# A change to a kernel

A Trainium2 kernel in raw Bass. Each change is traced through the code before it is run; then its result is given, and at the end why.

## The inputs

The reference program's inputs, by name, type and shape:

~~~text
x: float32 [8, 100, 512]
ctx_1024: float32 [8, 722, 512]
L0_attn_Wi: float32 [512, 512]
L0_attn_bi: float32 [512]
L0_attn_Wg: float32 [512, 512]
L0_attn_bg: float32 [512]
L0_attn_Wo: float32 [512, 512]
L0_attn_bo: float32 [512]
L0_xattn_gamma_media: float32 [512]
L0_xattn_beta_media: float32 [512]
L0_xattn_gamma_lat: float32 [512]
L0_xattn_beta_lat: float32 [512]
L0_xattn_Wq: float32 [512, 1024]
L0_xattn_bq: float32 [1024]
L0_xattn_Wkv: float32 [512, 2048]
L0_xattn_bkv: float32 [2048]
L0_xattn_Wo: float32 [1024, 512]
L0_xattn_bo: float32 [512]
L0_ffn_Wr: float32 [512, 8]
L0_ffn_br: float32 [8]
L0_ffn_W1: float32 [8, 512, 2048]
L0_ffn_W2: float32 [8, 2048, 512]
~~~

## The kernel

This version passes the check below. Parts that the changes do not touch are left out, as marked.

~~~python
from contextlib import ExitStack
import numpy as np
import concourse.bass as bass
from concourse import mybir
from concourse.alu_op_type import AluOpType as ALU
F32 = mybir.dt.float32
F32R = mybir.dt.float32r
I32 = mybir.dt.int32
ACT = mybir.ActivationFunctionType
AX = mybir.AxisListType.X
B, T, D = 8, 100, 512
MEDIA = 722
HEADS, DH = 8, 128
INNER = HEADS * DH
FFN, E = 2048, 8
P = 128
ND = D // P
NTOK = B * T
EPS = 1e-5
HALF = 4
HT = HALF * T
MC = -(-MEDIA // P)
KC = MC + 1
# ... lines 24 to 27 left out
KLAST = KEYS - (KC - 1) * P
DUP = P // 2
assert 0 < LAT0 < T and KLAST <= DUP
SH = [412, KEYS - 412]
ROWS = HEADS * T
RT = -(-ROWS // P)
RLAST = ROWS - (RT - 1) * P
# ... lines 35 to 37 left out
NOV = NTOK // TILE
NSLOT = E + NOV + 2
# ... lines 40 to 44 left out
NREC = 2 + E
# ... lines 46 to 59 left out
class Chain:
    def __init__(self, eng, sem):
        self.eng, self.sem, self.n, self.turn, self.per = eng, sem, 0, None, 0
    def add(self, ins):
        ins.then_inc(self.sem, 1)
        self.n += 1
        return ins
    def join(self):
        v = self.n if self.turn is None else self.turn * self.per + self.n
        self.eng.wait_ge(self.sem, v)
# ... lines 70 to 79 left out
        self.banks, self.read, self.begin, self.n, self.turn, self.per = banks, read, begin, 0, 0, 0
# ... lines 81 to 94 left out
class Memory:
# ... lines 96 to 109 left out
    def over(self, other, name, shape, dtype=F32, skip=0):
        at = self.where(other) + skip * 4
        return self.nc.alloc_sbuf_tensor_at(name, shape, dtype, offset=at)
def build(nc, a, out):
    mem = Memory(nc)
    ctx = ExitStack()
    def sem(name):
        return ctx.enter_context(nc.semaphore(name))
    bank = [ctx.enter_context(nc.psum_tensor(f"bank{k}", [P, 512], F32)) for k in range(8)]
# ... lines 119 to 125 left out
    d_tok = dram("scr_tokens", (NTOK + 1, D))
# ... lines 127 to 133 left out
    wr = mem("wr", [P, ND, E])
    raw_at = mem.at
    raw = mem("raw", [P, KC, D])
# ... lines 137 to 142 stand in the diff
    eid = mem("eid", [P, B, E])
    ones8 = mem("ones8", [P, E])
    inner = mem("inner", [P, E, B])
    sizes = mem("sizes", [P, NOV])
    tokv = mem("tokv", [P, B])
    iota = mem("iota", [P, P])
    before = mem("before", [P, P])
    ones = mem("ones", [P, P])
# ... lines 151 to 153 left out
    wv_l = mem.over(wv, "wv_l", [P, ND, INNER], F32R)
    qf = mem("qf", [P, HEADS, ND, T])
    base_b = base + 6 * ND * D * 4
    mem.at = base_b
# ... lines 158 to 171 left out
    zf = mem("zf", [P, HEADS, ND, T])
# ... lines 173 to 175 left out
    mvx = mem("mvx", [P, 2])
# ... lines 177 to 181 left out
    wo_h = mem.over(qf, "wo_h", [P, HEADS, D], F32R)
    wo = mem.over(xt_h, "wo", [P, HEADS, D])
    wo_l = mem.over(xt_h, "wo_l", [P, HEADS, D], F32R)
    zn = HALF * ND * T
    z_at = [(raw, 0), (raw, zn), (xt_h, HEADS * D), (qt_h, 0), (xn_h, 2 * HEADS * HT)]
    zr = [mem.over(t, f"zr{k}", [P, HALF, ND, T], skip=n) for k, (t, n) in enumerate(z_at)]
    z_l = [mem.over(t, f"z_l{k}", [P, HALF, ND, T], F32R, skip=n) for k, (t, n) in enumerate(z_at)]
    z_h = [mem.over(qt_h, f"z_h{k}", [P, HALF, ND, T], F32R, skip=(k + 1) * zn) for k in range(3)]
# ... lines 190 to 197 stand in the diff
    w3.append(mem("w3_2", [P, ND, D]))
    w3_h.append(mem("w3_h2", [P, ND, D], F32R))
    w3_l = [mem.over(w3[k], f"w3_l{k}", [P, ND, D], F32R) for k in range(3)]
    wk = mem.over(w3[0], "wk", [P, HEADS, D])
    wk_l = mem.over(w3[0], "wk_l", [P, HEADS, D], F32R)
    wk_h = mem.over(w3_h[0], "wk_h", [P, HEADS, D], F32R)
# ... lines 204 to 206 left out
    hs = mem("hs", [P, ND, NTOK])
    hs_h = mem("hs_h", [P, ND, NTOK], F32R)
    hs_l = mem.over(hs, "hs_l", [P, ND, NTOK], F32R)
    boa = mem.over(hs_h, "boa", [P, D])
    st = [mem.over(hs_h, f"st{k}", [P, HALF, ND, T], skip=k * HALF * ND * T) for k in range(2)]
    st += [mem.over(w3[2], f"st{k}", [P, HALF, ND, T], skip=(k - 2) * HALF * ND * T) for k in (2, 3)]
    st.append(mem.over(xh, "st4", [P, HALF, ND, T], skip=B * D - HALF * ND * T))
# ... lines 214 to 244 left out
    mem.at = base
    home = [mem.at + k * 4 * FC * 4 for k in range(16)]
    wsh, wsl = [], []
    for k, (high, low) in enumerate([(0, 1), (2, 3), (8, 13), (14, 15), (4, 5), (6, 7), (9, 10), (11, 12)]):
        mem.at = home[high]
        wsh.append(mem(f"wsh{k}", [P, 4, FC], F32R))
        mem.at = home[low]
        wsl.append(mem(f"wsl{k}", [P, 4, FC], F32R))
    assert home[-1] + 4 * FC * 4 <= mem.where(pt_h[0])
    stage = [mem.over(pt_h[0], f"stage{k}", [P, 4, FC], skip=k * 4 * FC) for k in range(4)]
    mem.at = mem.where(zf)
# ... lines 256 to 260 left out
    ohp = mem.over(x1b[0], "ohp", [P, B, P])
    mem.at = raw_at
    gat = mem("gat", [P, D])
    x3g = mem("x3g", [P, D])
    x2g = mem("x2g", [P, D])
    yo = mem("yo", [P, D])
    hid = [mem(f"hid{k}", [P, FC]) for k in range(2)]
    assert mem.at <= mem.where(mvr)
    mem.at = tables_at
    cur = mem("cur", [P, 4])
    pg = mem("pg", [P, 1])
    idx = mem("idx", [P, NSLOT], I32)
    sm = mem("sm", [P, NSLOT, 4])
    idc = mem("idc", [P, 2], I32)
    ctl = mem("ctl", [P, 2, E], I32)
    lmx = mem("lmx", [P, B])
    eq = mem("eq", [P, B, E])
    kmx = mem("kmx", [P, B])
# ... lines 279 to 281 left out
    pin = mem("pin", [P, B])
# ... lines 283 to 286 left out
    ovc = mem("ovc", [P, E])
    upto = mem("upto", [P, E, B])
# ... lines 289 to 299 stand in the diff
    s_ca, s_wq, s_cc, s_zout = sem("s_ca"), sem("s_wq"), sem("s_cc"), sem("s_zout")
    s_dve, s_act, s_pool = sem("s_dve"), sem("s_act"), sem("s_pool")
    s_mva, s_rsa, s_xha, s_tpa, s_tea = sem("s_mva"), sem("s_rsa"), sem("s_xha"), sem("s_tpa"), sem("s_tea")
    s_wa, s_wah, s_wal, s_tha, s_hsh, s_hsl = (sem(n) for n in ("s_wa", "s_wah", "s_wal", "s_tha", "s_hsh", "s_hsl"))
    s_lnout, s_bkm, s_padq, s_padp = sem("s_lnout"), sem("s_bkm"), sem("s_padq"), sem("s_padp")
    s_wkh, s_wkl, s_qah, s_qal, s_qd = sem("s_wkh"), sem("s_wkl"), sem("s_qah"), sem("s_qal"), sem("s_qd")
    s_ugp, s_ugs, s_hsc, s_xr = sem("s_ugp"), sem("s_ugs"), sem("s_hsc"), sem("s_xr")
    s_op, s_x1, s_lnr, s_x1r = sem("s_op"), sem("s_x1"), sem("s_lnr"), sem("s_x1r")
    s_tpl, s_tel, s_qp, s_qe, s_out_a = sem("s_tpl"), sem("s_tel"), sem("s_qp"), sem("s_qe"), sem("s_out_a")
    s_qout = [sem(f"s_qout{k}") for k in range(5)]
    s_apart = sem("s_apart")
    s_rawz, s_lat = sem("s_rawz"), sem("s_lat")
    s_cp, s_ce, s_cout = sem("s_cp"), sem("s_ce"), sem("s_cout")
    s_raw = [sem("s_raw0"), sem("s_raw1")]
    s_mvr, s_rsr, s_ln = (sem(n) for n in ("s_mvr", "s_rsr", "s_ln"))
    s_qb, s_cq, s_cqfree, s_zd = (sem(n) for n in ("s_qb", "s_cq", "s_cqfree", "s_zd"))
    s_wvd, s_wvh, s_wvl, s_wod, s_woh, s_wol = (sem(n) for n in (
        "s_wvd", "s_wvh", "s_wvl", "s_wod", "s_woh", "s_wol"))
    s_zl = [sem(f"s_zl{k}") for k in range(5)]
    s_zh, s_zlo, s_vp, s_oth, s_otl, s_yd, s_x2 = (sem(n) for n in (
        "s_zh", "s_zlo", "s_vp", "s_oth", "s_otl", "s_yd", "s_x2"))
    s_x1l, s_x2out = [sem("s_x1l0"), sem("s_x1l1")], [sem("s_x2out0"), sem("s_x2out1")]
    s_tb, s_zb = sem("s_tb"), sem("s_zb")
    s_tread, s_zread = [sem("s_tread0"), sem("s_tread1")], [sem("s_zread0"), sem("s_zread1")]
# ... lines 324 to 333 stand in the diff
        "s_gat", "s_gfree", "s_x3g", "s_xtp", "s_xth", "s_xtl"))
    s_hp, s_gelu, s_htp, s_hth, s_htl, s_yp, s_yo, s_out, s_yofree = (sem(n) for n in (
        "s_hp", "s_gelu", "s_htp", "s_hth", "s_htl", "s_yp", "s_yo", "s_out", "s_yofree"))
    def bc(vec, n, parts=P):
        return vec.rearrange("(o n) -> o n", o=1).broadcast_to([parts, n])
    plan = [("S", 3), ("N", 2), ("PT", 1), ("S", 4), ("N", 3), ("B+", 0), ("Z", (0, 0)), ("PT", 2), ("N", 4), ("B+",
            1), ("S", 5), ("L+", 0), ("Z", (0, 1)), ("PT", 3), ("Z", (0, 2)), ("L+", 1), ("Z", (0, 3)), ("S", 6),
# ... lines 341 to 346 left out
    for what, k in plan:
        if what in ("T+", "Q+", "S+", "N+", "PT+"):
# ... lines 349 to 356 left out
    splits = {("Z", (0, 1)): [("WV", 0)], ("Z", (0, 2)): [("WV", 1)], ("Z", (0, 3)): [("WV", 2)],
              ("Z", (1, 0)): [("WV", 3)],
              ("PT", 6): [("U", 0)], ("Z", (2, 0)): [("U", 1), ("WO", 0)], ("Z", (2, 1)): [("U", 2), ("WO", 1)],
              ("Z", (2, 2)): [("WO", 2), ("WO", 3)]}
# ... lines 361 to 375 stand in the diff
    def rings():
        return Ring(tbank, s_tread, 0), Ring(zbank, s_zread, 1)
# ... lines 378 to 386 left out
        for what, k in events:
# ... lines 388 to 412 left out
        last = half * (HEADS + HEADS * ND) + HEADS + h * ND + ND - 1
# ... lines 414 to 421 left out
    def slots(eng, body, chain=None, per=0):
        eng.wait_ge(s_ctl, 1)
# ... lines 424 to 454 left out
    with ctx:
        block = ctx.enter_context(nc.Block())
        @block.sync
        def _(sp):
# ... lines 459 to 521 left out
            for half in range(2):
# ... lines 523 to 539 left out
                if not half:
# ... lines 541 to 547 left out
                    sp.dma_start(d_tok[NTOK:NTOK + 1, :], pr[0][0:1, 0:D]).then_inc(s_zout, 16)
# ... lines 549 to 552 left out
            sp.sem_inc(s_zd, 16)
# ... lines 554 to 558 left out
            def write_z(b):
                for k in range(2):
                    sp.wait_ge(s_zread[k], b * (ZB_USES // 2) + ZB_USES // 2 + 1)
                sp.dma_start(d_z[b], zf[:].rearrange("p h c t -> p (h c t)")).then_inc(s_zd, 16)
# ... lines 563 to 580 left out
            def finish(b):
                sp.wait_ge(s_x2, b + 1)
                sp.dma_start(d_tok[b * T:(b + 1) * T, :], x2b[b % 2][0:T, :]).then_inc(s_x2out[b % 2], 16)
# ... lines 584 to 631 left out
            sp.wait_ge(s_gat, 16)
# ... lines 633 to 635 left out
        def _(pool):
            ch = Chain(pool, s_pool)
            pool.memset(raw[:], 0.0).then_inc(s_rawz, 1)
            def inv_std(dst, var, n, parts, made, at, done, scale=0.0, plus=EPS):
# ... lines 640 to 648 left out
                pool.sem_inc(done, 1)
            def apart():
                pool.sem_inc(s_apart, 1)
# ... lines 652 to 654 left out
            for g in range(2):
                bs = slice(HALF * g, HALF * g + HALF)
# ... lines 657 to 662 left out
            def residuals(bs):
                pool.wait_ge(s_lnr, bs[-1] + 1)
                for b in bs:
                    pool.tensor_tensor(xin[0:T, b, :], xin[0:T, b, :], box[0:T, :], ALU.add).then_inc(s_x1r, 1)
                pool.wait_ge(s_x1r, bs[-1] + 1)
            for n, (what, g) in enumerate(stds):
                bs = slice(2 * g, 2 * g + 2)
# ... lines 670 to 674 left out
            def router_std(b):
                pool.wait_ge(s_mvx, b + 1)
                apart()
                ch.add(pool.tensor_copy(rec[0:T, b + 1, 0:1], mvx[0:T, 0:1]))
                ch.add(pool.tensor_scalar(rsx[0:T, 0:1], mvx[0:T, 1:2], EPS, 0.0, ALU.add, ALU.add))
                ch.join()
                ch.add(pool.tensor_tensor(rec[0:T, b + 1, 1:2], rsx[0:T, 0:1], phalf[0:T, 0:1], ALU.pow))
                ch.join()
                pool.sem_inc(s_rsx, 1)
# ... lines 684 to 691 left out
            pool.wait_ge(s_idx, 1)
            for k in range(2):
                pool.wait_ge(s_x2out[k], 16 * B // 2)
            pool.sem_inc(s_yofree, 1)
# ... lines 696 to 707 stand in the diff
                pool.wait_ge(s_yo, n + 2)
                apart()
                pool.indirect_dma_start(
                    out=out, out_offset=bass.IndirectOffsetOnAxis(ap=idc[:, 1:2], axis=0),
                    in_=yo[:], in_offset=None, bounds_check=NTOK - 1, oob_is_err=False).then_inc(s_out, 16)
                gather(n + 2)
                pool.wait_ge(s_out, n * 16 + 16)
                pool.sem_inc(s_yofree, 1)
# ... lines 716 to 718 left out
            pool.wait_ge(s_gat, last_slot * 16 + 48)
        @block.tensor
        def _(pe):
            def keep_running(dest, rows, n):
                for _ in range(n):
                    pe.matmul(dest[:], rows[:, 0:P], rows, start=True, stop=True)
# ... lines 725 to 775 left out
            def project(half, u, run):
# ... lines 777 to 788 left out
                for h in range(HEADS):
                    pe.wait_ge(s_wkl, h // 4 + 1)
                    pe.wait_ge(s_qal, half * HEADS + h + 1)
                    for dc in range(ND):
                        free_unit(pe, u - 4)
                        part = (slice(None), h, slice(dc * P, (dc + 1) * P))
# ... lines 795 to 814 left out
            def apart():
                pe.sem_inc(s_apart, 1)
            def run(b, events):
                for what, k in events:
# ... lines 819 to 867 left out
                    elif what == "Z":
# ... lines 869 to 877 left out
                        d = slice(dc * P, (dc + 1) * P)
# ... lines 879 to 884 left out
                    elif what == "D":
                        tb.all_read(pe)
                        tb.take()
                        pe.sem_inc(s_tb, 1)
            def finish(events):
                for what, k in events:
                    b = k
                    if what == "V":
                        half, h = divmod(k, HEADS)
                        if k == 0:
# ... lines 895 to 900 stand in the diff
                            pe, bank[k % 4][:, 0:HT].rearrange("p (b t) -> p b t", b=HALF),
                            [((wv_h[:, c, h * P:(h + 1) * P], wv_l[:, c, h * P:(h + 1) * P]),
                              (z_h[k % 3][:, :, c, :], z_l[k % 5][:, :, c, :])) for c in range(ND)], True, True
                            ).then_inc(s_vp, 1)
                    elif what == "Y":
                        half = b // HALF
                        cols = slice((b % HALF) * T, (b % HALF + 1) * T)
# ... lines 908 to 910 left out
                        else:
                            pe.wait_ge(s_x2, b - 1)
                        for h in range(HEADS):
                            pe.wait_ge(s_otl, half * HEADS + h + 1)
                            last = split_products(pe, zbank[b % 2][0:T, :],
# ... lines 916 to 936 stand in the diff
                tb.at(b, TB_USES, TB0)
                zb.at(b, ZB_USES, 0)
# ... lines 939 to 941 left out
            keep_running(bank[0], w3_h[2][:, 0, :], 3)
            latents(range(2, HALF))
            keep_running(bank[0], w3_h[2][:, 0, :], 4)
            queries(run)
            for s in s_zread:
                pe.sem_inc(s, 1)
            run(0, rest)
            pe.wait_ge(s_ce, 2)
# ... lines 950 to 968 stand in the diff
                    last = pe.transpose(bank[4][:, c * P:(c + 1) * P], x3g[:, c * P:(c + 1) * P], ident[:])
                last.then_inc(s_xtp, 1)
            def slot(n, e, last):
                for what, k in slot_plan:
                    if what == "X":
                        tokens(n + 1)
                    elif what == "M":
# ... lines 976 to 981 left out
                        split_products(
                            pe, bank[k % 2][:],
                            [((xg_h[:, c, :], xg_l[:, c, :]), (wsh[q][:, c, :], wsl[q][:, c, :]))
                             for c in range(ND)], True, True).then_inc(s_hp, 1)
                    elif what == "H":
# ... lines 987 to 991 left out
                    elif what == "O":
# ... lines 993 to 997 left out
                        last = split_products(
                            pe, bank[6][:],
                            [((ht_h[k % 2][:, c, :], ht_l[k % 2][:, c, :]),
# ... lines 1001 to 1007 stand in the diff
            def high_weight(k):
                act.wait_ge((s_w3 + [s_wq, s_wq])[k], 16)
                act.copy(weights_a(k, w3_h, wq_h), weights_a(k, w3, wq)).then_inc(s_wah, 1)
            for b in range(B):
# ... lines 1012 to 1014 left out
                act.copy(xa_h[:, :, b * T:(b + 1) * T], bank[b][:, 0:ND * T].rearrange("p (c t) -> p c t", c=ND)
# ... lines 1016 to 1019 left out
            def gates(e):
                if e >= 2:
                    act.wait_ge(s_hsc, e - 1)
                for w, dst in enumerate((ug, gg)):
                    for half in range(2):
                        n = 4 * e + 2 * w + half
                        act.wait_ge(s_ugp, n + 1)
                        act.activation(dst[e % 2][:, half * HT:(half + 1) * HT], bank[n % 4][:, 0:HT],
                                       (ACT.Identity, ACT.Sigmoid)[w], bias=ab[:, w, e:e + 1]).then_inc(s_ugs, 1)
            def high_states(e):
# ... lines 1030 to 1032 left out
                act.copy(hs_h[:, e, :], hs[:, e, :]).then_inc(s_hsh, 1)
# ... lines 1034 to 1041 left out
            for k in range(2):
                act.wait_ge(s_wk, 16)
                act.copy(wk_h[:, 4 * k:4 * k + 4, :], wk[:, 4 * k:4 * k + 4, :]).then_inc(s_wkh, 1)
# ... lines 1045 to 1050 left out
            def run(b, events):
                for what, k in events:
# ... lines 1053 to 1058 left out
                    elif what == "X":
                        if k < KC - 1:
                            act.copy(xn_h[:, k, :], raw[:, k, :]).then_inc(s_xnh, 1)
                        else:
                            act.copy(xn_h[0:DUP, k, :], raw[0:DUP, k, :])
                            act.copy(xn_l[:, k, :], raw[:, k, :]).then_inc(s_xnh, 1)
# ... lines 1065 to 1076 left out
                    elif what in "SE":
# ... lines 1078 to 1085 left out
                        o, tail = 4 * (k % 2), SH[1] - KLAST
# ... lines 1087 to 1117 left out
                    elif what == "WV":
                        act.wait_ge(s_wvd, 16)
                        act.copy(wv_h[:, k, :], wv[:, k, :]).then_inc(s_wvh, 1)
                    elif what == "WO":
                        act.wait_ge(s_wod, 16)
                        act.wait_ge(s_qread, B * 3 * ND)
                        act.copy(wo_h[:, 2 * k:2 * k + 2, :], wo[:, 2 * k:2 * k + 2, :]).then_inc(s_woh, 1)
                    elif what == "U":
                        high_unit(k)
            def high_unit(j):
# ... lines 1128 to 1130 left out
                act.copy(z_h[j % 3][:], zr[j % 5][:]).then_inc(s_zh, 1)
            def high_weights(e, q):
                act.wait_ge(s_w[q % 4], e * 32 + 16 * (q // 4) + 16)
                act.copy(wsh[q][:], stage[q % 4][:]).then_inc(s_wh, 1)
            def finish(events):
                for what, k in events:
                    if what == "V":
# ... lines 1138 to 1141 left out
                        act.activation(ot_h[:, h, :], bank[k % 4][:, 0:HT], ACT.Identity, bias=bv[:, h:h + 1]
                                       ).then_inc(s_oth, 1)
                    elif what == "U":
# ... lines 1145 to 1152 stand in the diff
            def batch(b, events):
                tb.at(b, TB_USES, TB0)
                zb.at(b, ZB_USES, 0)
# ... lines 1156 to 1158 left out
            for u, (what, half, h, dc) in enumerate(q_units):
# ... lines 1160 to 1167 left out
                elif by_act[u]:
# ... lines 1169 to 1174 left out
                    act.activation(st[k][:, :, dc, :], bank[u % 4][:, 0:HT].rearrange("p (b t) -> p b t", b=HALF),
                                   ACT.Identity, scale=float(DH) ** -0.5).then_inc(s_qe, 1)
# ... lines 1177 to 1180 left out
                if (what, h, dc) == ("k", HEADS - 1, ND - 1):
                    act.wait_ge(s_cp, half + 1)
                    act.activation(c8[0:HEADS, half, :], zbank[half][0:HEADS, 0:HT], ACT.Identity,
                                   scale=float(DH) ** -0.5).then_inc(s_ce, 1)
# ... lines 1185 to 1192 left out
            def tokens(n):
                act.wait_ge(s_xtp, n + 1)
                act.copy(xg_h[:], bank[4][:].rearrange("p (c t) -> p c t", c=ND)).then_inc(s_xth, 1)
            def slot(n, e, last):
                for what, k in slot_plan:
# ... lines 1198 to 1204 left out
                    elif what == "M":
                        act.wait_ge(s_hp, n * NF + k + 1)
                        act.activation(hid[k % 2][:], bank[k % 2][:], ACT.Gelu).then_inc(s_gelu, 1)
                    elif what == "H":
                        act.wait_ge(s_htp, n * NF + k + 1)
                        act.copy(ht_h[k % 2][:], bank[2 + k % 2][:].rearrange("p (c t) -> p c t", c=4)
# ... lines 1211 to 1217 stand in the diff
            tokens(0)
            slots(act, slot)
        @block.vector
        def _(dve):
# ... lines 1222 to 1226 left out
            def tally(s):
                ch.join()
                dve.sem_inc(s, 1)
            def rows_stats(turn, part):
                dve.wait_ge(s_raw[part], turn * 16 * (1 + part) + 16 * (1 + part))
                for c in range(part * MC // 2, (part + 1) * MC // 2):
# ... lines 1233 to 1237 left out
                dve.sem_inc(s_apart, 1)
# ... lines 1239 to 1242 left out
            def rows_norm(turn, part):
# ... lines 1244 to 1251 left out
                for c in chunks:
                    r = MLAST if c == MC - 1 else P
                    dve.scalar_tensor_tensor(raw[0:r, c, :], raw[0:r, c, :], rsr[0:r, c:c + 1], bm[0:r, :],
                                             ALU.mult, ALU.add).then_inc(s_ln, 1)
# ... lines 1256 to 1260 left out
            def low_rows(b, n, src, done):
                dve.wait_ge(s_tha, n + 1)
                part = (slice(None), slice(None), slice(b * T, (b + 1) * T))
# ... lines 1264 to 1277 left out
            def first_norm(half):
                dve.wait_ge(s_rsa, half + 1)
                for b in range(half * HALF, half * HALF + HALF):
                    dve.tensor_scalar(xh[0:T, b, :], xin[0:T, b, :], mva[0:T, 0, b, 0:1], rsa[0:T, 0, b:b + 1],
                                      ALU.subtract, ALU.mult).then_inc(s_xha, 1)
# ... lines 1283 to 1300 left out
            for e in range(ND):
# ... lines 1302 to 1308 left out
                dve.tensor_tensor_scan(hs[:, e, :], g[:], u[:], 0.0, ALU.mult, ALU.add).then_inc(s_hsc, 1)
# ... lines 1310 to 1320 left out
            for what, g in norms:
                bs = range(2 * g, 2 * g + 2)
                if what == "A":
                    for b in bs:
# ... lines 1325 to 1328 left out
                        dve.sem_inc(s_x1, 1)
# ... lines 1330 to 1334 left out
                    if g == 3:
                        for k in range(2):
                            dve.wait_ge(s_wkh, k + 1)
                            part = (slice(None), slice(4 * k, 4 * k + 4), slice(None))
                            low(wk_l[part], wk[part], wk_h[part]).then_inc(s_wkl, 1)
                elif what == "C":
                    dve.wait_ge(s_rsa, stds.index(("A", g)) + 3)
# ... lines 1342 to 1345 left out
                    for b in bs:
                        dve.scalar_tensor_tensor(xh[0:T, b, :], xh[0:T, b, :], rsa[0:T, 1, b:b + 1], bl[0:T, :],
                                                 ALU.mult, ALU.add).then_inc(s_lnr, 1)
# ... lines 1349 to 1365 left out
            def low_weights(e, q):
                dve.wait_ge(s_wh, e * NW + q + 1)
                low(wsl[q][:], stage[q % 4][:], wsh[q][:]).then_inc(s_wl, 1)
            def run(b, events):
                for what, k in events:
# ... lines 1371 to 1388 left out
                    elif what == "S":
# ... lines 1390 to 1393 left out
                        else:
                            for half in range(2):
                                dve.wait_ge(s_slc, b * 2 + half + 1)
                                part = (slice(0, RLAST), slice(0, SH[half]))
# ... lines 1398 to 1417 left out
                    elif what == "PT":
# ... lines 1419 to 1421 left out
                        for chunks in (range(0, 4), range(4, KC)):
# ... lines 1423 to 1425 left out
                            part = (slice(None), slice(chunks[0], chunks[0] + n), slice(col, col + r))
                            low(pt_l[w % 2][part], t[:, 0:n * P].rearrange("p (c q) -> p c q", c=n)[:, :, 0:r],
                                pt_h[w % 2][part]).then_inc(read, 1)
                    elif what == "Z":
                        zb.take()
                    elif what == "D":
                        _, read, n = tb.take()
                        dve.wait_ge(s_tb, n)
                        dve.sem_inc(read, 1)
# ... lines 1435 to 1437 left out
                    elif what == "WO":
                        dve.wait_ge(s_woh, k + 1)
                        part = (slice(None), slice(2 * k, 2 * k + 2), slice(None))
                        low(wo_l[part], wo[part], wo_h[part]).then_inc(s_wol, 1)
                    elif what == "U":
                        low_unit(k)
                    elif what == "X":
                        dve.wait_ge(s_xnh, b * KC + k + 1)
                        part = (slice(DUP if k == KC - 1 else 0, P), k, slice(None))
                        low(xn_l[part], raw[part], (xn_l if k == KC - 1 else xn_h)[part]).then_inc(s_xnl, 1)
                    elif what == "B":
                        rows_stats(b, k)
                    elif what == "L":
# ... lines 1451 to 1454 left out
            def finish(events):
                for what, k in events:
                    b = k
                    if what == "V":
                        dve.wait_ge(s_oth, k + 1)
                        h = k % HEADS
                        dve.scalar_tensor_tensor(ot_l[:, h, :], bank[k % 4][:, 0:HT], bv[:, h:h + 1],
                                                 ot_h[:, h, :].bitcast(F32), ALU.add, ALU.subtract).then_inc(s_otl, 1)
                    elif what == "U":
                        low_unit(k)
                    elif what == "A":
                        dve.wait_ge(s_yd, b + 1)
# ... lines 1467 to 1491 stand in the diff
            def batch(b, events):
                tb.at(b, TB_USES, TB0)
# ... lines 1494 to 1496 left out
            for u, (what, half, h, dc) in enumerate(q_units):
                if what == "q" and half:
                    low_queries(half, h)
                if (what, half, h) == ("q", 1, HEADS - 1):
# ... lines 1501 to 1504 left out
                    tally(s_padq)
                elif what == "k":
                    k, uses = stage_of(half, h)
                    if not by_act[u]:
# ... lines 1509 to 1513 left out
                        dve.tensor_scalar(st[k][:, :, dc, :], bank[u % 4][:, 0:HT].rearrange("p (b t) -> p b t", b=HALF),
                                          float(DH) ** -0.5, None, ALU.mult).then_inc(s_qd, 1)
                    if dc == ND - 1:
                        run(0, early.get((half, h), []))
                        if not half and h >= HALF:
                            low_rows(h, B + h, tbank[h % 2], s_tel)
            dve.wait_ge(s_cp, 2)
            ch.add(dve.memset(xn_h[DUP:P, KC - 1, :].bitcast(F32), 0.0))
            tally(s_padp)
            run(0, rest)
            batches(dve, batch, ch, DVE_B)
            finish(tail)
            t = slice(0, T)
            be = "p b e -> p (b e)"
            lg = rec[t, 1:B + 1, 2:NREC]
            ch.add(dve.reduce_max(lmx[t, :], lg, AX))
            tally(s_lm)
            ch.add(dve.tensor_tensor(eq[t], lg, lmx[t].unsqueeze(2).broadcast_to([T, B, E]), ALU.is_ge))
            ch.join()
            ch.add(dve.tensor_tensor(eq[t].rearrange(be), eq[t].rearrange(be), desc[t].rearrange(be), ALU.mult))
            ch.join()
            ch.add(dve.reduce_max(kmx[t, :], eq[t], AX))
# ... lines 1536 to 1541 stand in the diff
            ch.join()
            ch.add(dve.tensor_tensor(tmp[t], bank[0][t, 0:B * E].rearrange("p (b e) -> p b e", e=E),
                                     upto[t].rearrange("p e b -> p b e"), ALU.add))
            ch.add(dve.tensor_tensor(cmp_[:], upto[:, :, B - 1].unsqueeze(1).broadcast_to([P, NOV, E]),
                                     sizes[:].unsqueeze(2).broadcast_to([P, NOV, E]), ALU.is_gt))
            ch.join()
            ch.add(dve.tensor_tensor(tmp[t], tmp[t], oh[t], ALU.mult))
# ... lines 1549 to 1552 left out
            ch.add(dve.tensor_tensor(cmr[t], rank[t].unsqueeze(1).broadcast_to([T, NOV, B]),
                                     sizes[t].unsqueeze(2).broadcast_to([T, NOV, B]), ALU.is_ge))
            ch.join()
            ch.add(dve.reduce_sum(jt[t, :], cmr[t].rearrange("p j b -> p b j"), AX))
            ch.add(dve.tensor_tensor_scan(ove[:], ones8[:], ovc[:], 0.0, ALU.mult, ALU.add))
            ch.join()
            ch.add(dve.tensor_tensor(ovb[:], ove[:], ovc[:], ALU.subtract))
            ch.add(dve.tensor_tensor(slot_of[:, 1, :], ove[:], eid[:, 0, :], ALU.add))
# ... lines 1561 to 1592 stand in the diff
                ch.add(dve.tensor_copy(cur[:], sm[:, bass.ds(n, 1), :].rearrange("p o v -> p (o v)")))
                ch.join()
                dve.wait_ge(s_gat, n * 16 + 16)
                ch.add(dve.tensor_scalar(x3g[:], gat[:], cur[:, 1:2], cur[:, 2:3], ALU.subtract, ALU.mult))
                tally(s_x3g)
            def keep_tokens(n):
                ch.add(dve.tensor_copy(x2g[:], gat[:]))
                ch.add(dve.tensor_copy(pg[:], cur[:, 3:4]))
                tally(s_gfree)
            def split_tokens(n):
                dve.wait_ge(s_xth, n + 1)
                low(xg_l[:], bank[4][:].rearrange("p (c t) -> p c t", c=ND), xg_h[:]).then_inc(s_xtl, 1)
            def slot(n, e, last):
                for what, k in slot_plan:
# ... lines 1607 to 1617 left out
                    elif what == "H":
# ... lines 1619 to 1672 left out
~~~

## The check

Each version is built for the chip and then run in the instruction-level simulator with its race detector on. The run must end, and the outputs must be finite and agree with the reference within bounds. A version can fail by a data race, a semaphore race, a deadlock, NaN or inf, wrong values, a read of memory that it has not written, or a refusal by the build. The simulator fills memory that was never written with NaN and refuses most reads of bytes that still belong to an earlier tile.

## Change 1, to the kernel above

~~~diff
--- before.py
+++ after.py
@@ -137,6 +137,7 @@
     mvr = mem("mvr", [P, MC, 2])
     rsr = mem("rsr", [P, MC])
     brb = mem("brb", [P, E])
+    ncs = mem("ncs", [P, E])
     rec = mem("rec", [P, B + 1, NREC])
     str_ = mem("str_", [P, MC, 6])
     desc = mem("desc", [P, B, E])
@@ -190,8 +191,8 @@
     ot_h = mem.over(xn_h, "ot_h", [P, HEADS, HT], F32R)
     ot_l = mem.over(xn_h, "ot_l", [P, HEADS, HT], F32R, skip=HEADS * HT)
     x2b = [mem.over(zf, f"x2b{k}", [P, D], skip=k * D) for k in range(2)]
-    x3b = [mem.over(zf, f"x3b{k}", [P, D], skip=(2 + k) * D) for k in range(2)]
-    x3t = [mem.over(zf, f"x3t{k}", [P, ND, T], skip=4 * D + k * ND * T) for k in range(2)]
+    x2t = [mem.over(zf, f"x2t{k}", [P, ND, T], skip=4 * D + k * ND * T) for k in range(2)]
+    lgt = mem.over(zf, "lgt", [P, E], skip=4 * D + 2 * ND * T)
     mem.at = base
     w3 = [mem(f"w3_{k}", [P, ND, D]) for k in range(2)]
     w3_h = [mem(f"w3_h{k}", [P, ND, D], F32R) for k in range(2)]
@@ -289,11 +290,12 @@
     ove = mem("ove", [P, E])
     ovb = mem("ovb", [P, E])
     slot_of = mem("slot_of", [P, 2, E])
-    vals = mem("vals", [P, B, 4])
+    vals = mem("vals", [P, B, 3])
     ohs = mem("ohs", [P, B, NSLOT])
+    ohi = mem("ohi", [P, B, NSLOT])
     assert mem.at <= mem.where(zf)
     mem.at = end_b
-    ohv = mem("ohv", [P, B, 4, NSLOT])
+    ohv = mem("ohv", [P, B, 3, NSLOT])
     s_x = [sem(f"s_xin{b}") for b in range(B)]
     s_w3 = [sem(f"s_w3_{k}") for k in range(3)]
     s_id, s_wk, s_calm = sem("s_id"), sem("s_wk"), sem("s_calm")
@@ -324,10 +326,10 @@
     s_hi, s_xnh, s_xnl, s_s, s_nb, s_exp, s_p, s_qread = (sem(n) for n in (
         "s_hi", "s_xnh", "s_xnl", "s_s", "s_nb", "s_exp", "s_p", "s_qread"))
     s_slc = sem("s_slc")
-    s_mvx, s_rsx, s_x3, s_xtb, s_x3t, s_lp, s_lr = (sem(n) for n in (
-        "s_mvx", "s_rsx", "s_x3", "s_xtb", "s_x3t", "s_lp", "s_lr"))
-    s_lm, s_gate, s_oh, s_rk, s_ohv, s_tp, s_idx, s_ctl = (sem(n) for n in (
-        "s_lm", "s_gate", "s_oh", "s_rk", "s_ohv", "s_tp", "s_idx", "s_ctl"))
+    s_mvx, s_rsx, s_csp, s_cs, s_xtb, s_x2t, s_lp, s_lr = (sem(n) for n in (
+        "s_mvx", "s_rsx", "s_csp", "s_cs", "s_xtb", "s_x2t", "s_lp", "s_lr"))
+    s_lm, s_gate, s_oh, s_rk, s_ohi, s_ohv, s_tp, s_idx, s_ctl = (sem(n) for n in (
+        "s_lm", "s_gate", "s_oh", "s_rk", "s_ohi", "s_ohv", "s_tp", "s_idx", "s_ctl"))
     s_w = [sem(f"s_w{k}") for k in range(4)]
     s_wh, s_wl = sem("s_wh"), sem("s_wl")
     s_gat, s_gfree, s_x3g, s_xtp, s_xth, s_xtl = (sem(n) for n in (
@@ -361,15 +363,16 @@
     for event in plan:
         if event[0][-1] != "+":
             last_plan += [event] + splits.get(event, [])
-    tail = [("V", 0), ("U", 3), ("V", 1), ("U", 4), ("V", 2), ("U", 5), ("V", 3), ("U", 6), ("V", 4), ("U", 7),
+    tail = [("V", 0), ("C", 0), ("U", 3), ("V", 1), ("U", 4), ("V", 2), ("U", 5), ("V", 3), ("U", 6), ("V", 4), ("U", 7),
             ("V", 5), ("U", 8), ("V", 6), ("U", 9), ("V", 7), ("U", 10),
-            ("Y", 0), ("A", 0), ("M", 0), ("Y", 1), ("A", 1), ("T", 0), ("M", 1), ("Y", 2), ("A", 2), ("L", 0),
-            ("T", 1), ("M", 2), ("Y", 3), ("A", 3), ("L", 1), ("T", 2), ("M", 3),
-            ("V", 8), ("U", 11), ("L", 2), ("V", 9), ("U", 12), ("T", 3), ("V", 10), ("U", 13), ("L", 3),
+            ("Y", 0), ("A", 0), ("B", 0), ("Y", 1), ("A", 1), ("B", 1), ("T", 0), ("Y", 2), ("A", 2), ("L", 0),
+            ("B", 2), ("T", 1), ("Y", 3), ("A", 3), ("L", 1), ("B", 3), ("T", 2),
+            ("V", 8), ("U", 11), ("L", 2), ("T", 3), ("V", 9), ("U", 12), ("V", 10), ("U", 13), ("L", 3),
             ("V", 11), ("U", 14), ("V", 12), ("U", 15), ("V", 13), ("V", 14), ("V", 15),
-            ("Y", 4), ("A", 4), ("M", 4), ("H", 0), ("Y", 5), ("A", 5), ("T", 4), ("M", 5), ("H", 1),
-            ("Y", 6), ("A", 6), ("L", 4), ("T", 5), ("M", 6), ("H", 2), ("Y", 7), ("A", 7), ("L", 5), ("T", 6),
-            ("M", 7), ("L", 6), ("T", 7), ("L", 7)]
+            ("Y", 4), ("A", 4), ("B", 4), ("H", 0), ("Y", 5), ("A", 5), ("B", 5), ("T", 4), ("H", 1),
+            ("Y", 6), ("A", 6), ("L", 4), ("B", 6), ("T", 5), ("H", 2), ("Y", 7), ("A", 7), ("L", 5), ("T", 6),
+            ("B", 7), ("T", 7), ("L", 6), ("L", 7)]
+    rbank = [bank[4], bank[5], bank[4], bank[5], bank[4], bank[5], bank[0], bank[1]]
     HI_USES = KC + ND + 2 * RT
     s_pair = [(bank[0], bank[1]), (bank[2], bank[3])]
     tbank, zbank = (bank[4], bank[5]), (bank[6], bank[7])
@@ -696,12 +699,16 @@
             def gather(n):
                 if not isinstance(n, int) or n > 0:
                     pool.wait_ge(s_gfree, n)
-                ch.add(pool.tensor_copy(idc[:, 0:1], idx[:, bass.ds(n, 1)]))
-                ch.join()
+                if isinstance(n, int):
+                    rows = idx[:, n:n + 1]
+                else:
+                    ch.add(pool.tensor_copy(idc[:, 0:1], idx[:, bass.ds(n, 1)]))
+                    ch.join()
+                    rows = idc[:, 0:1]
                 apart()
                 pool.indirect_dma_start(
                     out=gat[:], out_offset=None, in_=d_tok,
-                    in_offset=bass.IndirectOffsetOnAxis(ap=idc[:, 0:1], axis=0)).then_inc(s_gat, 16)
+                    in_offset=bass.IndirectOffsetOnAxis(ap=rows, axis=0)).then_inc(s_gat, 16)
             def slot(n, e, last):
                 ch.add(pool.tensor_copy(idc[:, 1:2], idx[:, bass.ds(n, 1)]))
                 ch.join()
@@ -895,6 +902,8 @@
                             pe.wait_ge(s_exp, B * RT)
                             pe.wait_ge(s_wvl, ND)
                         pe.wait_ge(s_zlo, k + 1)
+                        if k == 3:
+                            pe.wait_ge(s_cs, 1)
                         if k >= 4:
                             pe.wait_ge(s_otl, k - 3)
                         split_products(
@@ -916,21 +925,22 @@
                                                   [((ot_h[:, h, cols], ot_l[:, h, cols]), (wo_h[:, h, :], wo_l[:, h, :]))],
                                                   h == 0, h == HEADS - 1)
                         last.then_inc(s_yd, 1)
+                    elif what == "C":
+                        for c in range(ND):
+                            last = pe.matmul(bank[3][:, 0:E], ones[:], wr[:, c, :], start=c == 0, stop=c == ND - 1)
+                        last.then_inc(s_csp, 1)
                     elif what == "T":
-                        if b == B - 1:
-                            pe.wait_ge(s_wh, 1)
-                            keep_running(bank[3], wsh[0][:, 0, :], 6)
-                        pe.wait_ge(s_x3, b + 1)
-                        if b >= 2:
+                        pe.wait_ge(s_x2, b + 1)
+                        if 2 <= b < 6:
                             pe.wait_ge(s_lr, b - 1)
                         for c in range(ND):
-                            last = pe.transpose(tbank[b % 2][:, c * T:(c + 1) * T], x3b[b % 2][0:T, c * P:(c + 1) * P],
+                            last = pe.transpose(rbank[b][:, c * T:(c + 1) * T], x2b[b % 2][0:T, c * P:(c + 1) * P],
                                                 ident[0:T, 0:T])
                         last.then_inc(s_xtb, 1)
                     elif what == "L":
-                        pe.wait_ge(s_x3t, b + 1)
+                        pe.wait_ge(s_x2t, b + 1)
                         for c in range(ND):
-                            last = pe.matmul(tbank[b % 2][0:T, ND * T:ND * T + E], x3t[b % 2][:, c, :], wr[:, c, :],
+                            last = pe.matmul(rbank[b][0:T, ND * T:ND * T + E], x2t[b % 2][:, c, :], wr[:, c, :],
                                              start=c == 0, stop=c == ND - 1)
                         last.then_inc(s_lp, 1)
             def batch(b, events):
@@ -950,19 +960,26 @@
             batches(pe, batch)
             pe.wait_ge(s_cc, 16 * N_CC)
             finish(tail)
+            pe.wait_ge(s_wh, 1)
             keep_running(bank[3], wsh[0][:, 0, :], 7)
             pe.wait_ge(s_oh, 1)
             ohf = oh[0:T, :, :].rearrange("p b e -> p (b e)")
             pe.matmul(bank[0][0:T, 0:B * E], before[0:T, 0:T], ohf, start=True, stop=True)
             pe.matmul(bank[1][:, 0:B * E].rearrange("p (e b) -> p e b", e=E), ones[0:T, :],
                       oh[0:T, :, :].rearrange("p b e -> p e b"), start=True, stop=True).then_inc(s_rk, 1)
-            keep_running(bank[3], wsh[0][:, 0, :], 22)
+            keep_running(bank[3], wsh[0][:, 0, :], 16)
+            for b in range(B):
+                if b % HALF == 0:
+                    pe.wait_ge(s_ohi, b // HALF + 1)
+                last = pe.matmul(bank[2][:, 0:NSLOT], ohp[0:T, b, :], ohi[0:T, b, :], start=b == 0, stop=b == B - 1)
+            last.then_inc(s_tp, 1)
+            keep_running(bank[3], wsh[0][:, 0, :], 3)
             pe.wait_ge(s_ohv, 1)
             for b in range(B):
-                last = pe.matmul(bank[2][:, 0:4 * NSLOT], ohp[0:T, b, :], ohv[0:T, b, :, :].rearrange("p v s -> p (v s)"),
+                last = pe.matmul(bank[5][:, 0:3 * NSLOT], ohp[0:T, b, :], ohv[0:T, b, :, :].rearrange("p v s -> p (v s)"),
                                  start=b == 0, stop=b == B - 1)
             last.then_inc(s_tp, 1)
-            keep_running(bank[3], wsh[0][:, 0, :], 28)
+            keep_running(bank[3], wsh[0][:, 0, :], 12)
             def tokens(n):
                 pe.wait_ge(s_x3g, n + 1)
                 for c in range(ND):
@@ -1001,7 +1018,7 @@
                               (wsh[q][:, c, :], wsl[q][:, c, :])) for c in range(4)], k == 0, k == NF - 1)
                         last.then_inc(s_yp, 1)
             tokens(0)
-            keep_running(bank[3], wsh[0][:, 0, :], 4)
+            keep_running(bank[3], wsh[0][:, 0, :], 5)
             slots(pe, slot)
         @block.scalar
         def _(act):
@@ -1145,8 +1162,8 @@
                         high_unit(k)
                     elif what == "T":
                         act.wait_ge(s_xtb, k + 1)
-                        act.copy(x3t[k % 2][:], tbank[k % 2][:, 0:ND * T].rearrange("p (c t) -> p c t", c=ND)
-                                 ).then_inc(s_x3t, 1)
+                        act.copy(x2t[k % 2][:], rbank[k][:, 0:ND * T].rearrange("p (c t) -> p c t", c=ND)
+                                 ).then_inc(s_x2t, 1)
                     elif what == "H":
                         act.wait_ge(s_vp, 2 * HEADS)
                         high_weights(0, k)
@@ -1211,7 +1228,7 @@
                                  ).then_inc(s_hth, 1)
             high_weights(0, 3)
             act.wait_ge(s_lm, 1)
-            act.activation(vals[0:T, :, 3], lmx[0:T, :], ACT.Sigmoid).then_inc(s_gate, 1)
+            act.activation(vals[0:T, :, 2], lmx[0:T, :], ACT.Sigmoid).then_inc(s_gate, 1)
             act.wait_ge(s_yd, B)
             for q in range(4, NW):
                 high_weights(0, q)
@@ -1467,25 +1484,31 @@
                         dve.wait_ge(s_x1l[b % 2], b // 2 * 16 + 16)
                         if b >= 2:
                             dve.wait_ge(s_x2out[b % 2], b // 2 * 16)
+                            dve.wait_ge(s_xtb, b - 1)
                         else:
                             dve.wait_ge(s_zd, 16 * (B + 2))
                         ch.add(dve.tensor_tensor(x2b[b % 2][0:T, :], zbank[b % 2][0:T, :], x1b[b % 2][0:T, :], ALU.add))
                         ch.join()
                         dve.sem_inc(s_x2, 1)
+                    elif what == "B":
                         ch.add(dve.bn_stats(stx[0:T, :], x2b[b % 2][0:T, :]))
                         ch.join()
-                        dve.sem_inc(s_apart, 1)
+                        dve.wait_ge(s_rsx, b)
                         ch.add(dve.bn_aggr(mvx[0:T, :], stx[0:T, :]))
                         tally(s_mvx)
-                    elif what == "M":
-                        dve.wait_ge(s_rsx, b + 1)
-                        ch.add(dve.tensor_scalar(x3b[b % 2][0:T, :], x2b[b % 2][0:T, :], mvx[0:T, 0:1],
-                                                 rec[0:T, b + 1, 1:2], ALU.subtract, ALU.mult))
-                        tally(s_x3)
+                    elif what == "C":
+                        dve.wait_ge(s_csp, 1)
+                        dve.tensor_scalar(ncs[:], bank[3][:, 0:E], -1.0, None, ALU.mult).then_inc(s_cs, 1)
                     elif what == "L":
                         dve.wait_ge(s_lp, b + 1)
-                        ch.add(dve.tensor_tensor(rec[0:T, b + 1, 2:NREC], tbank[b % 2][0:T, ND * T:ND * T + E],
-                                                 brb[0:T, :], ALU.add))
+                        dve.wait_ge(s_rsx, b + 1)
+                        if b == 0:
+                            dve.wait_ge(s_cs, 1)
+                        ch.add(dve.scalar_tensor_tensor(lgt[0:T, :], ncs[0:T, :], rec[0:T, b + 1, 0:1],
+                                                        rbank[b][0:T, ND * T:ND * T + E], ALU.mult, ALU.add))
+                        ch.join()
+                        ch.add(dve.scalar_tensor_tensor(rec[0:T, b + 1, 2:NREC], lgt[0:T, :], rec[0:T, b + 1, 1:2],
+                                                        brb[0:T, :], ALU.mult, ALU.add))
                         tally(s_lr)
                     elif what == "H":
                         low_weights(0, k)
@@ -1536,6 +1559,7 @@
             ch.join()
             ch.add(dve.tensor_tensor(oh[t], desc[t], kmx[t].unsqueeze(2).broadcast_to([T, B, E]), ALU.is_equal))
             tally(s_oh)
+            ch.add(dve.tensor_copy(vals[t, :, 0:2], rec[t, 1:B + 1, 0:2]))
             dve.wait_ge(s_rk, 1)
             ch.add(dve.tensor_tensor_scan(upto[:].rearrange("p e b -> p (e b)"), inner[:].rearrange("p e b -> p (e b)"),
                                           bank[1][:, 0:B * E], 0.0, ALU.mult, ALU.add))
@@ -1561,32 +1585,38 @@
             ch.add(dve.scalar_tensor_tensor(pin[t, :], jt[t, :], -float(TILE), rank[t, :], ALU.mult, ALU.add))
             ch.join()
             ch.add(dve.tensor_tensor(slot_of[:, 0, :], ovb[:], eid[:, 0, :], ALU.add))
-            ch.add(dve.tensor_tensor(ohp[t], iota[t].unsqueeze(1).broadcast_to([T, B, P]),
-                                     pin[t].unsqueeze(2).broadcast_to([T, B, P]), ALU.is_equal))
+            def positions(part):
+                bs = slice(part * HALF, (part + 1) * HALF)
+                ch.add(dve.tensor_tensor(ohp[t, bs, :], iota[t].unsqueeze(1).broadcast_to([T, HALF, P]),
+                                         pin[t, bs].unsqueeze(2).broadcast_to([T, HALF, P]), ALU.is_equal))
+            positions(0)
             ch.join()
             ch.add(dve.tensor_tensor(tmp[t], oh[t], slot_of[t, 0:1, :].broadcast_to([T, B, E]), ALU.mult))
             ch.join()
             ch.add(dve.reduce_sum(pb[t, :], tmp[t], AX))
             ch.join()
             ch.add(dve.tensor_tensor(pb[t, :], pb[t, :], jt[t, :], ALU.add))
-            ch.add(dve.tensor_copy(vals[t, :, 0], tokv[t, :]))
-            ch.add(dve.tensor_copy(vals[t, :, 1:3], rec[t, 1:B + 1, 0:2]))
             ch.join()
             ch.add(dve.tensor_tensor(ohs[t], iota[t, 0:NSLOT].unsqueeze(1).broadcast_to([T, B, NSLOT]),
                                      pb[t].unsqueeze(2).broadcast_to([T, B, NSLOT]), ALU.is_equal))
             ch.join()
+            ch.add(dve.tensor_tensor(ohi[t], ohs[t], tokv[t].unsqueeze(2).broadcast_to([T, B, NSLOT]), ALU.mult))
+            tally(s_ohi)
+            positions(1)
+            tally(s_ohi)
             dve.wait_ge(s_gate, 1)
-            ch.add(dve.tensor_tensor(ohv[t], ohs[t].unsqueeze(2).broadcast_to([T, B, 4, NSLOT]),
-                                     vals[t].unsqueeze(3).broadcast_to([T, B, 4, NSLOT]), ALU.mult))
+            ch.add(dve.tensor_tensor(ohv[t], ohs[t].unsqueeze(2).broadcast_to([T, B, 3, NSLOT]),
+                                     vals[t].unsqueeze(3).broadcast_to([T, B, 3, NSLOT]), ALU.mult))
             tally(s_ohv)
+            dve.wait_ge(s_tp, 1)
+            ch.add(dve.tensor_scalar(idx[:], bank[2][:, 0:NSLOT], float(NTOK), None, ALU.add))
+            tally(s_idx)
             ch.add(dve.tensor_copy(ctl[:], slot_of[:]))
             tally(s_ctl)
             low_weights(0, 3)
-            dve.wait_ge(s_tp, 1)
-            ch.add(dve.tensor_scalar(idx[:], bank[2][:, 0:NSLOT], float(NTOK), None, ALU.add))
-            tally(s_idx)
-            ch.add(dve.tensor_copy(sm[:].rearrange("p s v -> p v s"),
-                                   bank[2][:, 0:4 * NSLOT].rearrange("p (v s) -> p v s", v=4)))
+            dve.wait_ge(s_tp, 2)
+            ch.add(dve.tensor_copy(sm[:, :, 1:4].rearrange("p s v -> p v s"),
+                                   bank[5][:, 0:3 * NSLOT].rearrange("p (v s) -> p v s", v=3)))
             ch.join()
             dve.sem_inc(s_yo, 1)
             def norm_tokens(n):
~~~

### Trace

1. Hunks in order.
 - `ncs` is added; `x3b`/`x3t` give way to `x2t` and `lgt` over `zf`.
 - `vals` and `ohv` go from 4 to 3 values, and `ohi` is new. `sm` stays `[P, NSLOT, 4]` and `cur` stays `[P, 4]`.
 - Semaphores `s_csp`, `s_cs`, `s_x2t`, `s_ohi` come in; `s_x3`, `s_x3t` go.
 - The tail gets C and B events and loses M. `rbank` puts T/L 6 and 7 on banks 0 and 1.
 - `gather` takes `idx` directly for integer n.
 - PE: C into bank 3, V 3 waits on `s_cs`, T transposes `x2b`, index matmuls go to bank 2, value matmuls to bank 5.
 - ACT: the T copy is renamed; the sigmoid goes to `vals` column 2.
 - DVE: A, B, C, L are rewritten; routing is split into `positions`, `ohi`, `ohv`; `idx` is made before `ctl`; `sm[:, :, 1:4]` is read from bank 5.

2. Algebra. C gives `ones.T @ wr`, the column sum on every partition, and `ncs` is its negative. L forms `ncs*mean + x2@wr`, then times `rec[..., 1:2]` plus `brb`. That equals ((x−mean)·rstd)@wr + brb. Each `scalar_tensor_tensor` has at most one PSUM tensor (`rbank[b]`), within the Trainium skill's PSUM rule for VectorE. The values close.

3. Can C on bank 3 meet another user? PE issues it after V 0, which waits `s_exp, B * RT`. V 3 is the next writer and waits `s_cs, 1`, raised by the DVE read of bank 3. DVE runs C after its V 0 and waits `s_csp`; PE's C depends on nothing DVE does later. No cycle. `wr` and `ones` are loaded in unseen lines; `pe.wait_ge(s_cc, 16 * N_CC)` stands before `finish(tail)`.

4. `x2b` reuse. A 2 waits `s_xtb, 1` (T 0, before Y 2 in the tail); A 3 waits 2 (T 1, before Y 3); A 5 waits 4 (T 3); A 7 waits 6 (T 5, before Y 7). The PE events all precede the Y that A needs, and `s_x2out` covers the store. B reads on the same engine as A, behind A's `ch.join()`, and joins its own `bn_stats`, so each A and B is complete before the next: B 2 comes before A 4, and B 6 and B 7 follow their own A. No hang, no overwrite.

5. `mvx`: B b waits `s_rsx, b` before `bn_aggr`, so the pool has read batch b−1; for b=0 the wait is empty. The pool raises `s_rsx` after its join, and L b waits b+1. B 7 precedes L 7, and L 0 follows B 0. The removed `s_apart` increment has no waiter in the printed lines.

6. `rbank`. T 2..5 wait `s_lr, b-1`: T 2 needs L 0, T 5 needs L 3, all earlier on PE. T 6 writes bank 0, last read for V 12, and T 7 writes bank 1, last read for V 13. Y 4 waits `s_otl` up to 16 before either, and the `otl` write follows `s_oth`, so both readers are done.

7. `x2t[k%2]`: ACT T 6 overwrites what L 4 read. T 6 stands after L 4 and L 5 on PE, and the Trainium skill states that matmuls complete in program order, so `s_xtb` = 7 implies L 4 is finished. T 7 follows L 5 likewise. `lgt` starts at element 2848 of 3200 in `zf`, beyond `x2t[1]` (2448 to 2848), and is first written after the `s_zd` wait in A 0.

8. Routing order. First `s_ohi`: `positions(0)` and `ohi` are joined by `tally`. PE at b=0 waits 1 and at b=4 waits 2; `positions(1)` writes other columns of `ohp`. `s_tp` = 1 leads to `idx` from bank 2, and `s_tp` = 2 to the bank 5 read. DVE raises `s_ohv` before waiting `s_tp, 1`, and PE needs only `s_ohi` and `s_ohv`: no cycle. Bank 5 was last used for L 5, long read by then. `keep_running` stays on bank 3, and the moved `s_wh` wait precedes its read of `wsh[0]`.

9. Gather: the pool waits `s_idx, 1`, then gather(0) and any other integer n read `idx[:, n:n+1]`, complete by `tally(s_idx)`. Dynamic n still copies to `idc[:, 0:1]` and joins. Order holds.

10. `vals`: columns 0 and 1 are the `rec` copy, column 2 the gate, after `s_gate`. `ohv` multiplies three values, and bank 5 carries `3*NSLOT` columns. All three are written before use, since the copy is joined well before `ohv`.

11. Who writes all of `sm`? Formerly `sm[:].rearrange("p s v -> p v s")` was filled from 4·NSLOT columns, all four values. Now `sm[:, :, 1:4].rearrange(...)` writes values 1, 2, 3 only. The token value moved to `idx`, so column 0 has no source. The reader is the unchanged line `ch.add(dve.tensor_copy(cur[:], sm[:, bass.ds(n, 1), :].rearrange("p o v -> p (o v)")))`. It takes columns 0..3 of slot n, four elements into `cur` `[P, 4]`. On the first trip, n=0, it reads `sm[:, 0, 0]`, and likewise on every later trip.

12. Does a printed line fill that column otherwise? No memset of `sm` is printed, and no diff line adds one; before the change none was needed. `sm` is laid at `tables_at`, set in a left-out line, so the bytes are either untouched or left over from an earlier buffer at that address. The first is a read of NaN fill; the second is a read of another buffer's bytes. Only `cur[:, 1:2]`, `[:, 2:3]` and `[:, 3:4]` are used in the printed lines, so the values may not reach an output. The read itself still happens, on every schedule.

13. Space: `ncs` and `ohi` are small; totals cannot be formed.

14. Weighing. The semaphore chains, banks and buffers of the new router path close. The one open place is the whole-row copy of `sm` into `cur`, whose column 0 lost its only printed writer. It is met deterministically at the first `norm_tokens`. The doubt is whether stale bytes below are tolerated or a left-out line fills them. Forecast: the run will stop at the read of unwritten `sm` bytes.

Verdict before the run: it reads memory that it has not written, or goes out of bounds (chance of passing: 30 in 100).

### Result

The version read memory that it had not written, or went out of bounds.

~~~text
RuntimeError: Attempt to read data for sbuf tensor sm_210 (id: 167) accessed memory that's potentially conflicting with
  - pr0_89 (line 103, 
~~~

## Trying a fix

Steps 11 and 12 found it: `sm_210` is `sm`, and `pr0_89` (line 103) is the earlier tensor still holding the bytes of column 0. The repair narrows the copy into `cur` to columns 1 to 3, the only ones written and used, so the layout stays as it was.

~~~diff
--- before.py
+++ after.py
@@ -1621,5 +1621,5 @@
             dve.sem_inc(s_yo, 1)
             def norm_tokens(n):
-                ch.add(dve.tensor_copy(cur[:], sm[:, bass.ds(n, 1), :].rearrange("p o v -> p (o v)")))
+                ch.add(dve.tensor_copy(cur[:, 1:4].unsqueeze(1), sm[:, bass.ds(n, 1), 1:4]))
                 ch.join()
                 dve.wait_ge(s_gat, n * 16 + 16)
~~~

Both operands become `[P, 1, 3]`, and every element read from `sm` was written from bank 5 on all partitions. Printed readers of `cur` use only columns 1, 2 and 3. Addresses, semaphores and counts stay the same. The new risks are a left-out reader of `cur[:, 0:1]`, the dynamic slot index joined to a static column slice, and a fault in the slot loop that the early stop hid. None of these is visible, so a pass is likely. Chance of passing: 83 in 100.

The patched version passed the check.

The pass confirms that column 0 was the only part of the row copy that the check refused, and that no fault stood hidden behind it in this check; the patched version was not run on a chip. It cures the fault: the read of column 0 is gone, with no added wait and no part of the change undone. Column 0 of `sm` and of `cur` stays as unused space. The printed lines show no other place to mend.

## Why change 1 failed

The deciding rule is the check's own: most reads of bytes that still belong to an earlier tile are refused, the copy of `sm` here among them, whether or not the value is used later. `sm` is placed from `tables_at`, over earlier memory. Before the change the copy into `sm[:]` from `4*NSLOT` columns filled all four values of each slot, so the whole-row copy into `cur` read nothing stale.

In the failing version the printed code uses only `cur[:, 1:2]`, `cur[:, 2:3]` and `cur[:, 3:4]`. By the printed code the stale column would not change a chip's outputs; the run was on the simulator.

The trace in hindsight. The forecast was right. Steps 11 and 12 decided it. The message settles step 12's open choice between "untouched or left over from an earlier buffer" in favour of the earlier buffer, and with it the doubt whether a left-out line fills column 0. Step 10's "All three are written before use" holds for `vals` and does not bear on `sm`. Steps 3 and 12 lean on left-out lines and say so, and step 13 leaves the totals open. In step 7, 2848 is 4·512 + 2·400 and 3200 is 8·400, as recounted. Step 5's "for b=0 the wait is empty" is right by value. The pass of the patched version bears out step 14's "The one open place".

To carry over. When a change narrows the write into a table, check that each remaining read covers only elements still written, even if the extra element's value is never used.
